# A change to a kernel

A Trainium2 kernel in Tile for eight cores. Each change is traced through the code before it is run; then its result is given, and at the end why.

## The inputs

From the reference program:

~~~python
kernel_name = 'mk_prb_d1_jaxref_r4_1b7da6'
~~~

The reference program's inputs, by name, type and shape, before any split over the cores:

~~~text
L0_attn_hidden_states: bfloat16 [1, 2048, 1024]
L0_attn_in_proj_w: bfloat16 [10304, 1024]
L0_attn_conv_weight: bfloat16 [6144, 4]
L0_attn_conv_bias: bfloat16 [6144]
L0_attn_dt_bias: bfloat16 [64]
L0_attn_A_log: bfloat16 [64]
L0_attn_D: bfloat16 [64]
L0_attn_norm_weight: bfloat16 [4096]
L0_attn_out_proj_w: bfloat16 [1024, 4096]
L0_ffn_W_base: bfloat16 [1024, 1024]
L0_ffn_b_base: bfloat16 [1024]
L0_ffn_W_router: bfloat16 [8, 1024]
L0_ffn_A: bfloat16 [8, 16, 1024]
L0_ffn_B: bfloat16 [8, 1024, 16]
~~~

## The kernel

This version passes the check below.

~~~python
import concourse.bass as bass
import concourse.tile as tile
from concourse import mybir
from concourse.masks import make_identity
BF = mybir.dt.bfloat16
F32 = mybir.dt.float32
ALU = mybir.AluOpType
ACT = mybir.ActivationFunctionType
ALL = ("core_a", "core_b", "hbm")
RG = [list(range(8))]
L = 2048
DM = 1024
W = 512
NW = L // W
T = W // 8
Q = 128
NQ = W // Q
KT = DM // 128
NT = 6
EPS = 1e-5
def input_shard_spec():
    return {
        "L0_attn_dt_bias": (ALL,),
        "L0_attn_A_log": (ALL,),
        "L0_attn_D": (ALL,),
        "L0_attn_norm_weight": (ALL,),
        "L0_attn_out_proj_w": (None, ALL),
        "L0_ffn_W_base": (None, ALL),
        "L0_ffn_B": (None, ALL, None),
    }
class Exchange:
    def __init__(self, tc):
        self.tc = tc
    def __call__(self, out, in_, stream, **pattern):
        with self.tc.collective(
            replica_groups=RG, shared_outs=[out], sems=1, stream=stream
        ) as cc:
            (recv,) = cc.sems
            inc = cc.remote_dma_broadcast_einops(out, in_, remote_sem=recv, **pattern)
            cc.wait_inc(recv, inc, acquire=[out])
def kernel(tc, ins, outs):
    nc = tc.nc
    V, S, P, PE, SP = nc.vector, nc.scalar, nc.gpsimd, nc.tensor, nc.sync
    hs = ins["L0_attn_hidden_states"]
    in_w = ins["L0_attn_in_proj_w"]
    cw, cb = ins["L0_attn_conv_weight"], ins["L0_attn_conv_bias"]
    out = outs[0]
    exchange = Exchange(tc)
    pid = SP.partition_id()
    from contextlib import ExitStack
    with ExitStack() as es:
        es.enter_context(nc.allow_low_precision("bf16 intermediates")) if hasattr(nc, "allow_low_precision") else None
        const = es.enter_context(tc.sbuf_pool(name="const", bufs=1))
        keep = es.enter_context(tc.sbuf_pool(name="keep", bufs=1))
        xnp = es.enter_context(tc.sbuf_pool(name="xnp", bufs=3))
        ps = es.enter_context(tc.psum_pool(name="ps", bufs=1))
        def bank(name, tag, dtype=F32, shape=None, bufs=1):
            return ps.tile(shape or [128, 512], dtype, name=name, tag=tag, bufs=bufs)
        ident = const.tile([128, 128], BF, name="ident")
        make_identity(nc, ident[:])
        identf = const.tile([128, 128], F32, name="identf")
        make_identity(nc, identf[:])
        tri = const.tile([128, 128], F32, name="tri")
        P.memset(tri[:], 1.0)
        P.affine_select(out=tri[:], in_=tri[:], compare_op=ALU.is_ge, fill=0.0, base=0,
                        pattern=[[1, 128]], channel_multiplier=-1)
        ones = const.tile([128, 128], BF, name="ones")
        P.memset(ones[:], 1.0 / 512.0)
        epst = const.tile([128, 1], F32, name="epst")
        V.memset(epst[:], EPS)
        onet = const.tile([128, 1], F32, name="onet")
        V.memset(onet[:], 1.0)
        wstack = ExitStack()
        wbp = wstack.enter_context(tc.sbuf_pool(name="wbp", bufs=1, side="right"))
        sstack = ExitStack()
        st = sstack.enter_context(tc.sbuf_pool(name="st", bufs=1))
        xr = []
        for q in range(2):
            t = st.tile([128, DM], BF, name=f"xr{q}")
            for j in range(2):
                SP.dma_start(out=t[64 * j:64 * j + 64, :],
                             in_=hs[0, bass.ds(pid * T + (2 * q + j) * W, T), :])
            xr.append(t)
        wdt_raw = st.tile([8, DM], BF, name="wdt_raw")
        SP.dma_start(out=wdt_raw[:], in_=in_w[bass.ds(pid * 8 + 10240, 8), :])
        raw = {}
        def load_rows(c, base):
            t = st.tile([128, DM], BF, name=f"raw{c}", tag="raw", bufs=6)
            SP.dma_start(out=t[:], in_=in_w[bass.ds(base, 128), :])
            raw[c] = t
        row_base = {c: pid * 512 + (4096 + c * 128) for c in range(4)}
        row_base[4] = pid * 128 + 8192
        row_base[5] = pid * 128 + 9216
        for c in range(4):
            row_base[6 + c] = pid * 512 + c * 128
        order = [4, 5, 0, 1, 2, 3, 6, 7, 8, 9]
        for c in order[:2]:
            load_rows(c, row_base[c])
        dtb = const.tile([128, 8], BF, name="dtb")
        SP.dma_start(out=dtb[:], in_=ins["L0_attn_dt_bias"][:].partition_broadcast(128))
        alog = const.tile([128, 8], BF, name="alog")
        SP.dma_start(out=alog[:], in_=ins["L0_attn_A_log"][:].partition_broadcast(128))
        for c in order[2:6]:
            load_rows(c, row_base[c])
        cwb = const.tile([128, NT, 4], BF, name="cwb")
        cbb = const.tile([128, NT], BF, name="cbb")
        SP.dma_start(out=cwb[:, 0:4, :], in_=cw[bass.ds(pid * 512, 512), :].rearrange("(a p) k -> p a k", p=128))
        SP.dma_start(out=cwb[:, 4, :], in_=cw[bass.ds(pid * 128 + 4096, 128), :])
        SP.dma_start(out=cwb[:, 5, :], in_=cw[bass.ds(pid * 128 + 5120, 128), :])
        SP.dma_start(out=cbb[:, 0:4], in_=cb[bass.ds(pid * 512, 512)].rearrange("(a p) -> p a", p=128))
        SP.dma_start(out=cbb[:, 4:5], in_=cb[bass.ds(pid * 128 + 4096, 128)].rearrange("(a p) -> p a", p=128))
        SP.dma_start(out=cbb[:, 5:6], in_=cb[bass.ds(pid * 128 + 5120, 128)].rearrange("(a p) -> p a", p=128))
        for c in order[6:]:
            load_rows(c, row_base[c])
        wb_raw = st.tile([128, KT, 128], BF, name="wb_raw")
        SP.dma_start(out=wb_raw[:], in_=ins["L0_ffn_W_base"][:, :].rearrange("(a p) i -> p a i", p=128))
        bm_raw = st.tile([128, 8, 16], BF, name="bm_raw")
        SP.dma_start(out=bm_raw[:], in_=ins["L0_ffn_B"][:, :, :].rearrange("e o r -> o e r"))
        a_raw = st.tile([128, DM], BF, name="a_raw")
        SP.dma_start(out=a_raw[:], in_=ins["L0_ffn_A"][:, :, :].rearrange("e r d -> (e r) d"))
        r_raw = st.tile([8, DM], BF, name="r_raw")
        SP.dma_start(out=r_raw[:], in_=ins["L0_ffn_W_router"][:, :])
        wo_raw = st.tile([128, KT, 512], BF, name="wo_raw")
        SP.dma_start(out=wo_raw[:], in_=ins["L0_attn_out_proj_w"][:, :].rearrange("(a p) i -> p a i", p=128))
        nwb = const.tile([128, 4], BF, name="nwb")
        SP.dma_start(out=nwb[:], in_=ins["L0_attn_norm_weight"][:].rearrange("(a p) -> p a", p=128))
        dsb = const.tile([128, 4], BF, name="dsb")
        for h in range(2):
            SP.dma_start(out=dsb[64 * h:64 * h + 64, :],
                         in_=ins["L0_attn_D"][:].rearrange("(j two) -> two j", two=2)[h, :].partition_broadcast(64))
        bias = wbp.tile([128, 512], BF, name="bias")
        for h in range(2):
            SP.dma_start(out=bias[64 * h:64 * h + 64, :],
                         in_=ins["L0_ffn_b_base"][512 * h:512 * h + 512].partition_broadcast(64))
        xres = wbp.tile([128, NW, 512], BF, name="xres")
        for w in range(NW):
            for h in range(2):
                SP.dma_start(out=xres[64 * h:64 * h + 64, w, :],
                             in_=hs[0, bass.ds(pid * T + w * W, T), 512 * h:512 * h + 512])
        mine = []
        xn = []
        for q in range(2):
            stats = st.tile([128, 2, 6], F32, name="stats", bufs=2)
            for j in range(2):
                V.bn_stats(stats[:, j, :], xr[q][:, 512 * j:512 * j + 512])
            mv = st.tile([128, 2], F32, name="mv", bufs=2)
            V.bn_aggr(mv[:], stats[:].rearrange("p a b -> p (a b)"))
            rs = st.tile([128, 1], F32, name="rs", bufs=2)
            S.activation(rs[:], mv[:, 1:2], ACT.Ln, bias=epst[:])
            S.activation(rs[:], rs[:], ACT.Exp, scale=-0.5)
            xq = st.tile([128, DM], BF, name="xq", bufs=2)
            V.tensor_scalar(out=xq[:], in0=xr[q][:], scalar1=mv[:, 0:1], scalar2=rs[:], op0=ALU.subtract, op1=ALU.mult)
            tp = bank("tpx", "tr", BF, [128, KT, 2, T])
            for k in range(KT):
                PE.transpose(tp[:, k, :, :].rearrange("p a b -> p (a b)"), xq[:, 128 * k:128 * k + 128], ident[:])
            m = keep.tile([128, 2, KT, T], BF, name=f"mine{q}")
            V.tensor_copy(out=m[:, 0], in_=tp[:, :, 0, :])
            S.activation(m[:, 1], tp[:, :, 1, :], ACT.Copy)
            mine.append(m)
        def gather_xn(w):
            t = xnp.tile([128, 8, KT, T], BF, name="xn", tag="xn")
            exchange(t[:], mine[w // 2][:, w % 2], "xn", repeat="R p k f -> S p R k f")
            xn.append(t)
        gather_xn(0)
        gather_xn(1)
        win = {}
        flip = [0]
        def evac(dst, src):
            flip[0] += 1
            if flip[0] % 3:
                V.tensor_copy(out=dst, in_=src)
            else:
                S.activation(dst, src, ACT.Copy)
        def transpose_rows(src_of, n, name):
            tp = bank(name, "acc", BF, [128, KT, 128], bufs=2)
            for k in range(KT):
                PE.transpose(tp[:, k, :n], src_of(k), ident[:n, :n])
            return tp
        wdt = keep.tile([128, KT, 8], BF, name="wdt")
        tp = transpose_rows(lambda k: wdt_raw[:, 128 * k:128 * k + 128], 8, "tpd")
        V.tensor_copy(out=wdt[:], in_=tp[:, :, 0:8])
        for c in order:
            tp = transpose_rows(lambda k: raw[c][:, 128 * k:128 * k + 128], 128, "tpw")
            win[c] = keep.tile([128, KT, 128], BF, name=f"win{c}")
            evac(win[c][:], tp[:])
        wbs = st.tile([128, DM + 128], BF, name="wbs")
        tp = transpose_rows(lambda k: wb_raw[:, k, :], 128, "tpb")
        evac(wbs[:, 0:DM], tp[:].rearrange("p k a -> p (k a)"))
        tp = bank("tpm", "acc", BF, [128, KT, 128], bufs=2)
        PE.transpose(tp[:, 0, :], bm_raw[:].rearrange("p e r -> p (e r)"), ident[:])
        evac(wbs[:, DM:DM + 128], tp[:, 0, :])
        wb = wbp.tile([128, 8, DM + 128], BF, name="wb")
        exchange(wb[:], wbs[:], "w", repeat="R p f -> S p R f")
        gather_xn(2)
        nw = const.tile([128, 4], F32, name="nw")
        V.tensor_copy(out=nw[:], in_=nwb[:])
        wos = st.tile([128, 4, DM], BF, name="wos")
        for i in range(4):
            tp = transpose_rows(lambda k: wo_raw[:, k, 128 * i:128 * i + 128], 128, "tpo")
            V.tensor_scalar(out=wos[:, i, :], in0=tp[:].rearrange("p k a -> p (k a)"), scalar1=nw[:, i:i + 1],
                            scalar2=None, op0=ALU.mult)
        wo = keep.tile([128, 8, 4, DM], BF, name="wo")
        exchange(wo[:], wos[:], "w", repeat="R p i f -> S p R i f")
        av = const.tile([128, 8], F32, name="av")
        S.activation(av[:], alog[:], ACT.Exp)
        V.tensor_scalar(out=av[:], in0=av[:], scalar1=-1.0, scalar2=None, op0=ALU.mult)
        cwf = const.tile([128, NT, 4], F32, name="cwf")
        V.tensor_copy(out=cwf[:], in_=cwb[:])
        cbf = const.tile([128, NT], F32, name="cbf")
        V.tensor_copy(out=cbf[:], in_=cbb[:])
        dsf = const.tile([128, 4], F32, name="dsf")
        V.tensor_copy(out=dsf[:], in_=dsb[:])
        dtbf = const.tile([128, 8], F32, name="dtbf")
        V.tensor_copy(out=dtbf[:], in_=dtb[:])
        art = st.tile([128, KT, 136], BF, name="art")
        tp = transpose_rows(lambda k: a_raw[:, 128 * k:128 * k + 128], 128, "tpa")
        evac(art[:, :, 0:128], tp[:])
        tp = transpose_rows(lambda k: r_raw[:, 128 * k:128 * k + 128], 8, "tpr")
        V.tensor_copy(out=art[:, :, 128:136], in_=tp[:, :, 0:8])
        hwt = []
        for q in range(2):
            hp = bank("hp", "misc", F32, [128, 136])
            for k in range(KT):
                for j in range(2):
                    PE.matmul(hp[64 * j:64 * j + 64, :], mine[q][:, j, k, :], art[:, k, :],
                              start=(k == 0), stop=(k == KT - 1))
            lg = st.tile([128, 8], F32, name="lg", bufs=2)
            V.tensor_copy(out=lg[:], in_=hp[:, 128:136])
            m8 = st.tile([128, 8], F32, name="m8", bufs=2)
            V.max(out=m8[:], in_=lg[:])
            nm = st.tile([128, 1], F32, name="nm", bufs=2)
            V.tensor_scalar(out=nm[:], in0=m8[:, 0:1], scalar1=-1.0, scalar2=None, op0=ALU.mult)
            ex = st.tile([128, 9], F32, name="ex", bufs=2)
            S.activation(ex[:, 0:8], lg[:], ACT.Exp, bias=nm[:])
            S.activation(ex[:, 8:9], m8[:, 1:2], ACT.Exp, bias=nm[:])
            den = st.tile([128, 1], F32, name="den", bufs=2)
            V.tensor_scalar(out=den[:], in0=ex[:, 8:9], scalar1=1.0, scalar2=0.5, op0=ALU.add, op1=ALU.mult)
            V.reciprocal(den[:], den[:])
            wt = st.tile([128, 8], F32, name="wt", bufs=2)
            V.scalar_tensor_tensor(out=wt[:], in0=lg[:], scalar=m8[:, 1:2], in1=ex[:, 0:8], op0=ALU.is_ge, op1=ALU.mult)
            V.tensor_scalar(out=wt[:], in0=wt[:], scalar1=den[:], scalar2=None, op0=ALU.mult)
            hw = st.tile([128, 8, 16], BF, name="hw", bufs=2)
            V.tensor_tensor(out=hw[:], in0=hp[:, 0:128].rearrange("p (e r) -> p e r", e=8),
                            in1=wt[:].unsqueeze(2).to_broadcast([128, 8, 16]), op=ALU.mult)
            tp = bank("tph", "tr", BF, [128, 128])
            PE.transpose(tp[:], hw[:].rearrange("p e r -> p (e r)"), ident[:])
            t = wbp.tile([128, 2, T], BF, name=f"hwt{q}")
            V.tensor_copy(out=t[:].rearrange("p a b -> p (a b)"), in_=tp[:])
            hwt.append(t)
        sstack.close()
        wa = es.enter_context(tc.sbuf_pool(name="wa", bufs=2, reuse_waits="tile"))
        carry = const.tile([128, NT, 3], BF, name="carry")
        V.memset(carry[:], 0.0)
        dram = es.enter_context(tc.tile_pool(name="dram", bufs=2, space=bass.MemoryType.DRAM))
        conv_out = {}
        gates = {}
        scal = {}
        def proj(w, c):
            acc = bank("acc", "acc", bufs=2)
            for k in range(KT):
                PE.matmul(acc[:], win[c][:, k, :], xn[w][:, :, k, :], start=(k == 0), stop=(k == KT - 1))
            return acc
        def do_dt(w):
            dp = bank("dp", "misc", F32, [128, NQ, 8])
            for j in range(NQ):
                for k in range(KT):
                    for r in range(2):
                        PE.matmul(dp[64 * r:64 * r + 64, j, :], xn[w][:, 2 * j + r, k, :], wdt[:, k, :],
                                  start=(k == 0), stop=(k == KT - 1))
            z = wa.tile([128, NQ, 8], F32, name="z")
            V.tensor_tensor(out=z[:], in0=dp[:], in1=dtbf[:].unsqueeze(1).to_broadcast([128, NQ, 8]), op=ALU.add)
            e = wa.tile([128, NQ, 8], F32, name="ze")
            S.activation(e[:], z[:], ACT.Abs)
            S.activation(e[:], e[:], ACT.Exp, scale=-1.0)
            S.activation(e[:], e[:], ACT.Ln, bias=onet[:])
            dt = wa.tile([128, NQ, 8], F32, name="dt")
            V.scalar_tensor_tensor(out=dt[:], in0=z[:], scalar=0.0, in1=e[:], op0=ALU.max, op1=ALU.add)
            da = wa.tile([128, NQ, 8], F32, name="da")
            V.tensor_tensor(out=da[:], in0=dt[:], in1=av[:].unsqueeze(1).to_broadcast([128, NQ, 8]), op=ALU.mult)
            cp = bank("cp", "misc", F32, [128, NQ * 8])
            PE.matmul(cp[:], tri[:], da[:].rearrange("p a b -> p (a b)"), start=True, stop=True)
            cum = wa.tile([128, NQ * 8], F32, name="cum")
            V.tensor_copy(out=cum[:], in_=cp[:])
            ct = bank("ct", "misc", F32, [NQ * 8, 128])
            PE.transpose(ct[:], cum[:], identf[:])
            cts = wa.tile([NQ * 8, 128], F32, name="cts")
            V.tensor_copy(out=cts[:], in_=ct[:])
            dr = dram.tile([NQ * 8, 128], F32, name="dr")
            SP.dma_start(out=dr[:], in_=cts[:])
            scal[w] = (dt, cum, dr)
        def do_conv(w):
            t = wa.tile([128, NT, W], BF, name="cv")
            conv_out[w] = t
            for c in (4, 5, 0, 1, 2, 3):
                acc = proj(w, c)
                h = wa.tile([128, 3 + W], BF, name="h", bufs=3)
                V.tensor_copy(out=h[:, 0:3], in_=carry[:, c, :])
                S.activation(h[:, 3:], acc[:], ACT.Copy)
                pr = wa.tile([128, 4, W], BF, name="pr")
                S.activation(pr[:, 3, :], acc[:], ACT.Identity, scale=cwf[:, c, 3:4])
                for k in range(3):
                    V.tensor_scalar(out=pr[:, k, :], in0=h[:, k:k + W], scalar1=cwf[:, c, k:k + 1], scalar2=None,
                                    op0=ALU.mult)
                V.tensor_copy(out=carry[:, c, :], in_=h[:, W:W + 3])
                V.tensor_tensor(out=pr[:, 0:2, :], in0=pr[:, 0:2, :], in1=pr[:, 2:4, :], op=ALU.add)
                V.tensor_tensor(out=pr[:, 0, :], in0=pr[:, 0, :], in1=pr[:, 1, :], op=ALU.add)
                S.activation(t[:, c, :], pr[:, 0, :], ACT.Silu, bias=cbf[:, c:c + 1])
        def do_gate(w):
            g = wa.tile([128, 4, W], BF, name="sg", bufs=1)
            gates[w] = g
            for c in range(4):
                acc = proj(w, 6 + c)
                S.activation(g[:, c, :], acc[:], ACT.Silu)
        do_dt(0)
        do_conv(0)
        do_gate(0)
        ffn = []
        xb = wbp.tile([128, NW, 512], F32, name="xb") if False else None
        for w in range(NW):
            fp = bank("fp", "fin")
            m = mine[w // 2]
            for k in range(KT + 1):
                for h in range(2):
                    if k < KT:
                        lhs = m[:, w % 2, k, :]
                        rhs = wb[:, k, 512 * h:512 * h + 512]
                    else:
                        lhs = hwt[w // 2][:, w % 2, :]
                        rhs = wb[:, 4 * h:4 * h + 4, DM:DM + 128]
                    PE.matmul(fp[64 * h:64 * h + 64, :], lhs, rhs, start=(k == 0), stop=(k == KT))
            f = keep.tile([128, 512], F32, name=f"ffn{w}")
            V.tensor_tensor(out=f[:], in0=fp[:], in1=xres[:, w, :], op=ALU.add)
            P.tensor_tensor(out=f[:], in0=f[:], in1=bias[:], op=ALU.add)
            ffn.append(f)
        wstack.close()
        wb2 = es.enter_context(tc.sbuf_pool(name="wb2", bufs=2, reuse_waits="tile"))
        state = {}
        def do_scan(w):
            dt, cum, dr = scal[w]
            cv = conv_out[w]
            send = wb2.tile([128, 8, 4, T], BF, name="send", bufs=1)
            for half in range(2):
                y = wb2.tile([128, 4, 256], BF, name="y", bufs=1)
                ysq = wb2.tile([128, 4, 256], BF, name="ysq", bufs=1)
                for jj in range(2):
                    j = 2 * half + jj
                    t0 = j * Q
                    sl = slice(t0, t0 + Q)
                    cumb = wa.tile([128, 8, Q], F32, name="cumb")
                    SP.dma_start(out=cumb[:], in_=dr[8 * j:8 * j + 8, :].partition_broadcast(128))
                    eb = wb2.tile([128, 8, Q], BF, name="eb", bufs=1)
                    S.activation(eb[:], cumb[:], ACT.Exp)
                    P.tensor_tensor(out=cumb[:], in0=cumb[:],
                                    in1=cum[:, 8 * j:8 * j + 8].unsqueeze(2).to_broadcast([128, 8, Q]), op=ALU.subtract)
                    P.affine_select(out=cumb[:], in_=cumb[:], compare_op=ALU.is_ge, fill=-1.0e30, base=0,
                                    pattern=[[0, 8], [1, Q]], channel_multiplier=-1)
                    E = wb2.tile([128, 8, Q], BF, name="E")
                    S.activation(E[:], cumb[:], ACT.Exp)
                    tp = bank("tps", "tr", BF, [128, 5, 128])
                    for c in range(5):
                        PE.transpose(tp[:, c, :], cv[:, c, sl], ident[:])
                    xdt = wb2.tile([128, 8, 64], BF, name="xdt")
                    V.tensor_tensor(out=xdt[:], in0=tp[:, 0:4, :].rearrange("p a (b c) -> p (a b) c", b=2),
                                    in1=dt[:, j, :].unsqueeze(2).to_broadcast([128, 8, 64]), op=ALU.mult)
                    bt = wb2.tile([128, 128], BF, name="bt")
                    S.activation(bt[:], tp[:, 4, :], ACT.Copy)
                    cbp = bank("cbp", "misc", F32, [128, 128])
                    PE.matmul(cbp[:], cv[:, 4, sl], cv[:, 5, sl], start=True, stop=True)
                    cbs = wb2.tile([128, 128], BF, name="cbs")
                    V.tensor_copy(out=cbs[:], in_=cbp[:])
                    M = wb2.tile([128, 8, Q], BF, name="M")
                    V.tensor_tensor(out=M[:], in0=E[:], in1=cbs[:].unsqueeze(1).to_broadcast([128, 8, Q]), op=ALU.mult)
                    first = (w == 0 and j == 0)
                    last = (w == NW - 1 and j == NQ - 1)
                    if not first:
                        ce = wb2.tile([128, 8, Q], BF, name="ce")
                        V.tensor_tensor(out=ce[:], in0=eb[:], in1=cv[:, 5, sl].unsqueeze(1).to_broadcast([128, 8, Q]),
                                        op=ALU.mult)
                    yp = bank("yp", "Y", F32, [128, 4, Q])
                    for p4 in range(4):
                        for hh in range(2):
                            h = 2 * p4 + hh
                            PE.matmul(yp[64 * hh:64 * hh + 64, p4, :], xdt[:, h, :], M[:, h, :], start=True, stop=first)
                        if not first:
                            for hh in range(2):
                                h = 2 * p4 + hh
                                PE.matmul(yp[64 * hh:64 * hh + 64, p4, :], state["bf"][:, h, :], ce[:, h, :],
                                          start=False, stop=True)
                    if not last:
                        xw = wb2.tile([128, 8, 64], BF, name="xw")
                        V.tensor_tensor(out=xw[:], in0=xdt[:], in1=E[:, :, Q - 1:Q].to_broadcast([128, 8, 64]), op=ALU.mult)
                        sp = bank("sp", "S", F32, [128, 8, 64])
                        PE.matmul(sp[:].rearrange("p a b -> p (a b)"), bt[:], xw[:].rearrange("p a b -> p (a b)"),
                                  start=True, stop=True)
                        sn = wb2.tile([128, 8, 64], F32, name="sn")
                        if first:
                            V.tensor_copy(out=sn[:], in_=sp[:])
                        else:
                            P.tensor_tensor(out=sn[:], in0=state["f"][:], in1=eb[:, :, Q - 1:Q].to_broadcast([128, 8, 64]),
                                            op=ALU.mult)
                            V.tensor_tensor(out=sn[:], in0=sn[:], in1=sp[:], op=ALU.add)
                        sb = wb2.tile([128, 8, 64], BF, name="sb")
                        V.tensor_copy(out=sb[:], in_=sn[:])
                        state["f"], state["bf"] = sn, sb
                    for p4 in range(4):
                        V.scalar_tensor_tensor(out=y[:, p4, jj * Q:jj * Q + Q], in0=cv[:, p4, sl], scalar=dsf[:, p4:p4 + 1],
                                               in1=yp[:, p4, :], op0=ALU.mult, op1=ALU.add)
                    S.activation(ysq[:, :, jj * Q:jj * Q + Q], y[:, :, jj * Q:jj * Q + Q], ACT.Square)
                vp = bank("vp", "var", F32, [128, 256])
                for p4 in range(4):
                    PE.matmul(vp[:], ones[:], ysq[:, p4, :], start=(p4 == 0), stop=(p4 == 3))
                rf = wb2.tile([128, 256], F32, name="rf", bufs=1)
                S.activation(rf[:], vp[:], ACT.Ln, bias=epst[:])
                rb = wb2.tile([128, 256], BF, name="rb", bufs=1)
                S.activation(rb[:], rf[:], ACT.Exp, scale=-0.5)
                V.tensor_tensor(out=y[:], in0=y[:], in1=gates[w][:, :, 256 * half:256 * half + 256], op=ALU.mult)
                V.tensor_tensor(out=send[:, 4 * half:4 * half + 4, :, :].rearrange("p s i t -> p i s t"),
                                in0=y[:].rearrange("p i (s t) -> p i s t", s=4),
                                in1=rb[:].rearrange("p (s t) -> p s t", s=4).unsqueeze(1).to_broadcast([128, 4, 4, T]),
                                op=ALU.mult)
            recv = wb2.tile([128, 8, 4, T], BF, name="recv")
            exchange(recv[:], send[:], "y", rearrange="R p S i t -> S p R i t")
            return recv
        def do_final(w, recv):
            fp = bank("fo", "fin")
            for r in range(8):
                for i in range(4):
                    for h in range(2):
                        PE.matmul(fp[64 * h:64 * h + 64, :], recv[:, r, i, :], wo[:, r, i, 512 * h:512 * h + 512],
                                  start=(r == 0 and i == 0), stop=(r == 7 and i == 3))
            o = wb2.tile([128, 512], BF, name="o")
            V.tensor_tensor(out=o[:], in0=fp[:], in1=ffn[w][:], op=ALU.add)
            g = xnp.tile([128, 8, 512], BF, name="og", tag="xn")
            exchange(g[:], o[:], "o", repeat="R p f -> S p R f")
            for h in range(2):
                SP.dma_start(
                    out=out[0, w * W:(w + 1) * W, 512 * h:512 * h + 512].rearrange("(r t) c -> t r c", r=8),
                    in_=g[64 * h:64 * h + 64, :, :])
        recvs = {}
        for w in range(NW):
            recvs[w] = do_scan(w)
            if w == 0:
                gather_xn(3)
            if w + 1 < NW:
                do_dt(w + 1)
                do_conv(w + 1)
                do_gate(w + 1)
            if w >= 1:
                do_final(w - 1, recvs[w - 1])
        do_final(NW - 1, recvs[NW - 1])
~~~

## The check

Each version is built for the chip and then run in the instruction-level simulator with its race detector on. The run must end, and the outputs must be finite and agree with the reference within bounds. A version can fail by a data race, a semaphore race, a deadlock, NaN or inf, wrong values, a read of memory that it has not written, or a refusal by the build. The simulator fills memory that was never written with NaN and refuses most reads of bytes that still belong to an earlier tile. Tile gives a tile its slot at its first write; tiles of one tag take their slots in the order in which the code first writes them, while other ready work may be reordered; a deadlock over slots is found when the kernel is built.

## Change 1, to the kernel above

~~~diff
--- before.py
+++ after.py
@@ -18,6 +18,7 @@
 KT = DM // 128
 NT = 6
 EPS = 1e-5
+NSEM = 4 + 1 + 4 + 4 + 4
 def input_shard_spec():
     return {
         "L0_attn_dt_bias": (ALL,),
@@ -28,16 +29,6 @@
         "L0_ffn_W_base": (None, ALL),
         "L0_ffn_B": (None, ALL, None),
     }
-class Exchange:
-    def __init__(self, tc):
-        self.tc = tc
-    def __call__(self, out, in_, stream, **pattern):
-        with self.tc.collective(
-            replica_groups=RG, shared_outs=[out], sems=1, stream=stream
-        ) as cc:
-            (recv,) = cc.sems
-            inc = cc.remote_dma_broadcast_einops(out, in_, remote_sem=recv, **pattern)
-            cc.wait_inc(recv, inc, acquire=[out])
 def kernel(tc, ins, outs):
     nc = tc.nc
     V, S, P, PE, SP = nc.vector, nc.scalar, nc.gpsimd, nc.tensor, nc.sync
@@ -45,14 +36,15 @@
     in_w = ins["L0_attn_in_proj_w"]
     cw, cb = ins["L0_attn_conv_weight"], ins["L0_attn_conv_bias"]
     out = outs[0]
-    exchange = Exchange(tc)
     pid = SP.partition_id()
     from contextlib import ExitStack
     with ExitStack() as es:
         es.enter_context(nc.allow_low_precision("bf16 intermediates")) if hasattr(nc, "allow_low_precision") else None
         const = es.enter_context(tc.sbuf_pool(name="const", bufs=1))
         keep = es.enter_context(tc.sbuf_pool(name="keep", bufs=1))
-        xnp = es.enter_context(tc.sbuf_pool(name="xnp", bufs=3))
+        xn = [keep.tile([128, 8, KT, T], BF, name=f"xn{w}") for w in range(NW)]
+        wo = keep.tile([128, 8, 4, DM], BF, name="wo")
+        recv = [keep.tile([128, 8, 4, T], BF, name=f"recv{w}") for w in range(NW)]
         ps = es.enter_context(tc.psum_pool(name="ps", bufs=1))
         def bank(name, tag, dtype=F32, shape=None, bufs=1):
             return ps.tile(shape or [128, 512], dtype, name=name, tag=tag, bufs=bufs)
@@ -72,6 +64,15 @@
         V.memset(onet[:], 1.0)
         wstack = ExitStack()
         wbp = wstack.enter_context(tc.sbuf_pool(name="wbp", bufs=1, side="right"))
+        wb = wbp.tile([128, 8, DM + 128], BF, name="wb")
+        cc = es.enter_context(tc.collective(
+            replica_groups=RG, sems=NSEM,
+            shared_outs=[t[:] for t in (*xn, *recv, wo, wb)]))
+        free_sems = list(cc.sems)
+        def exchange(out, in_, **pattern):
+            sem = free_sems.pop(0)
+            inc = cc.remote_dma_broadcast_einops(out, in_, remote_sem=sem, **pattern)
+            cc.wait_inc(sem, inc, acquire=[out])
         sstack = ExitStack()
         st = sstack.enter_context(tc.sbuf_pool(name="st", bufs=1))
         xr = []
@@ -85,7 +86,7 @@
         SP.dma_start(out=wdt_raw[:], in_=in_w[bass.ds(pid * 8 + 10240, 8), :])
         raw = {}
         def load_rows(c, base):
-            t = st.tile([128, DM], BF, name=f"raw{c}", tag="raw", bufs=6)
+            t = st.tile([128, DM], BF, name=f"raw{c}", tag="raw", bufs=5)
             SP.dma_start(out=t[:], in_=in_w[bass.ds(base, 128), :])
             raw[c] = t
         row_base = {c: pid * 512 + (4096 + c * 128) for c in range(4)}
@@ -120,8 +121,11 @@
         SP.dma_start(out=a_raw[:], in_=ins["L0_ffn_A"][:, :, :].rearrange("e r d -> (e r) d"))
         r_raw = st.tile([8, DM], BF, name="r_raw")
         SP.dma_start(out=r_raw[:], in_=ins["L0_ffn_W_router"][:, :])
-        wo_raw = st.tile([128, KT, 512], BF, name="wo_raw")
-        SP.dma_start(out=wo_raw[:], in_=ins["L0_attn_out_proj_w"][:, :].rearrange("(a p) i -> p a i", p=128))
+        wo_raw = []
+        for i in range(4):
+            t = st.tile([128, KT, 128], BF, name=f"wo_raw{i}", tag="raw", bufs=5)
+            SP.dma_start(out=t[:], in_=ins["L0_attn_out_proj_w"][:, 128 * i:128 * i + 128].rearrange("(a p) i -> p a i", p=128))
+            wo_raw.append(t)
         nwb = const.tile([128, 4], BF, name="nwb")
         SP.dma_start(out=nwb[:], in_=ins["L0_attn_norm_weight"][:].rearrange("(a p) -> p a", p=128))
         dsb = const.tile([128, 4], BF, name="dsb")
@@ -138,7 +142,6 @@
                 SP.dma_start(out=xres[64 * h:64 * h + 64, w, :],
                              in_=hs[0, bass.ds(pid * T + w * W, T), 512 * h:512 * h + 512])
         mine = []
-        xn = []
         for q in range(2):
             stats = st.tile([128, 2, 6], F32, name="stats", bufs=2)
             for j in range(2):
@@ -148,19 +151,17 @@
             rs = st.tile([128, 1], F32, name="rs", bufs=2)
             S.activation(rs[:], mv[:, 1:2], ACT.Ln, bias=epst[:])
             S.activation(rs[:], rs[:], ACT.Exp, scale=-0.5)
-            xq = st.tile([128, DM], BF, name="xq", bufs=2)
+            xq = xr[q]
             V.tensor_scalar(out=xq[:], in0=xr[q][:], scalar1=mv[:, 0:1], scalar2=rs[:], op0=ALU.subtract, op1=ALU.mult)
             tp = bank("tpx", "tr", BF, [128, KT, 2, T])
             for k in range(KT):
                 PE.transpose(tp[:, k, :, :].rearrange("p a b -> p (a b)"), xq[:, 128 * k:128 * k + 128], ident[:])
-            m = keep.tile([128, 2, KT, T], BF, name=f"mine{q}")
+            m = wbp.tile([128, 2, KT, T], BF, name=f"mine{q}")
             V.tensor_copy(out=m[:, 0], in_=tp[:, :, 0, :])
             S.activation(m[:, 1], tp[:, :, 1, :], ACT.Copy)
             mine.append(m)
         def gather_xn(w):
-            t = xnp.tile([128, 8, KT, T], BF, name="xn", tag="xn")
-            exchange(t[:], mine[w // 2][:, w % 2], "xn", repeat="R p k f -> S p R k f")
-            xn.append(t)
+            exchange(xn[w][:], mine[w // 2][:, w % 2], repeat="R p k f -> S p R k f")
         gather_xn(0)
         gather_xn(1)
         win = {}
@@ -189,18 +190,17 @@
         tp = bank("tpm", "acc", BF, [128, KT, 128], bufs=2)
         PE.transpose(tp[:, 0, :], bm_raw[:].rearrange("p e r -> p (e r)"), ident[:])
         evac(wbs[:, DM:DM + 128], tp[:, 0, :])
-        wb = wbp.tile([128, 8, DM + 128], BF, name="wb")
-        exchange(wb[:], wbs[:], "w", repeat="R p f -> S p R f")
+        exchange(wb[:], wbs[:], repeat="R p f -> S p R f")
         gather_xn(2)
+        gather_xn(3)
         nw = const.tile([128, 4], F32, name="nw")
         V.tensor_copy(out=nw[:], in_=nwb[:])
         wos = st.tile([128, 4, DM], BF, name="wos")
         for i in range(4):
-            tp = transpose_rows(lambda k: wo_raw[:, k, 128 * i:128 * i + 128], 128, "tpo")
+            tp = transpose_rows(lambda k: wo_raw[i][:, k, :], 128, "tpo")
             V.tensor_scalar(out=wos[:, i, :], in0=tp[:].rearrange("p k a -> p (k a)"), scalar1=nw[:, i:i + 1],
                             scalar2=None, op0=ALU.mult)
-        wo = keep.tile([128, 8, 4, DM], BF, name="wo")
-        exchange(wo[:], wos[:], "w", repeat="R p i f -> S p R i f")
+            exchange(wo[:, :, i, :], wos[:, i, :], repeat="R p f -> S p R f")
         av = const.tile([128, 8], F32, name="av")
         S.activation(av[:], alog[:], ACT.Exp)
         V.tensor_scalar(out=av[:], in0=av[:], scalar1=-1.0, scalar2=None, op0=ALU.mult)
@@ -249,12 +249,11 @@
             hwt.append(t)
         sstack.close()
         wa = es.enter_context(tc.sbuf_pool(name="wa", bufs=2, reuse_waits="tile"))
+        EXPS, SILU = "natural_log_exp_and_others", "silu_and_others"
         carry = const.tile([128, NT, 3], BF, name="carry")
-        V.memset(carry[:], 0.0)
+        P.memset(carry[:], 0.0)
         dram = es.enter_context(tc.tile_pool(name="dram", bufs=2, space=bass.MemoryType.DRAM))
-        conv_out = {}
-        gates = {}
-        scal = {}
+        conv_out, pend, gates, scal = {}, {}, {}, {}
         def proj(w, c):
             acc = bank("acc", "acc", bufs=2)
             for k in range(KT):
@@ -288,34 +287,40 @@
             dr = dram.tile([NQ * 8, 128], F32, name="dr")
             SP.dma_start(out=dr[:], in_=cts[:])
             scal[w] = (dt, cum, dr)
-        def do_conv(w):
-            t = wa.tile([128, NT, W], BF, name="cv")
-            conv_out[w] = t
-            for c in (4, 5, 0, 1, 2, 3):
-                acc = proj(w, c)
-                h = wa.tile([128, 3 + W], BF, name="h", bufs=3)
-                V.tensor_copy(out=h[:, 0:3], in_=carry[:, c, :])
-                S.activation(h[:, 3:], acc[:], ACT.Copy)
-                pr = wa.tile([128, 4, W], BF, name="pr")
-                S.activation(pr[:, 3, :], acc[:], ACT.Identity, scale=cwf[:, c, 3:4])
-                for k in range(3):
-                    V.tensor_scalar(out=pr[:, k, :], in0=h[:, k:k + W], scalar1=cwf[:, c, k:k + 1], scalar2=None,
-                                    op0=ALU.mult)
-                V.tensor_copy(out=carry[:, c, :], in_=h[:, W:W + 3])
-                V.tensor_tensor(out=pr[:, 0:2, :], in0=pr[:, 0:2, :], in1=pr[:, 2:4, :], op=ALU.add)
-                V.tensor_tensor(out=pr[:, 0, :], in0=pr[:, 0, :], in1=pr[:, 1, :], op=ALU.add)
-                S.activation(t[:, c, :], pr[:, 0, :], ACT.Silu, bias=cbf[:, c:c + 1])
-        def do_gate(w):
-            g = wa.tile([128, 4, W], BF, name="sg", bufs=1)
-            gates[w] = g
-            for c in range(4):
-                acc = proj(w, 6 + c)
-                S.activation(g[:, c, :], acc[:], ACT.Silu)
+        def unit(w, c):
+            if w not in conv_out:
+                conv_out[w] = wa.tile([128, NT, W], BF, name="cv")
+                pend[w] = {}
+            acc = proj(w, c)
+            h = wa.tile([128, 3 + W], BF, name="h", bufs=2)
+            P.tensor_copy(out=h[:, 0:3], in_=carry[:, c, :])
+            S.activation(h[:, 3:], acc[:], ACT.Copy)
+            pr = wa.tile([128, 4, W], BF, name="pr")
+            S.activation(pr[:, 3, :], acc[:], ACT.Identity, scale=cwf[:, c, 3:4])
+            P.tensor_copy(out=carry[:, c, :], in_=h[:, W:W + 3])
+            for k in range(3):
+                V.tensor_scalar(out=pr[:, k, :], in0=h[:, k:k + W], scalar1=cwf[:, c, k:k + 1], scalar2=None,
+                                op0=ALU.mult)
+            V.tensor_tensor(out=pr[:, 0:2, :], in0=pr[:, 0:2, :], in1=pr[:, 2:4, :], op=ALU.add)
+            V.tensor_tensor(out=conv_out[w][:, c, :], in0=pr[:, 0, :], in1=pr[:, 1, :], op=ALU.add)
+        def silu(w, c):
+            t = conv_out[w]
+            S.activation(t[:, c, :], t[:, c, :], ACT.Silu, bias=cbf[:, c:c + 1])
+        def gate_raw(w, c):
+            if w not in gates:
+                gates[w] = wa.tile([128, 4, W], BF, name="sg", bufs=1)
+            acc = proj(w, 6 + c)
+            S.activation(gates[w][:, c, :], acc[:], ACT.Copy)
+        manual = es.enter_context(tc.manual_schedule(engines={mybir.EngineType.Activation}))
         do_dt(0)
-        do_conv(0)
-        do_gate(0)
+        S.preload_act_table_set(SILU)
+        for n, c in enumerate((4, 5, 0, 1, 2, 3)):
+            unit(0, c)
+            if n:
+                silu(0, (4, 5, 0, 1, 2, 3)[n - 1])
+        silu(0, 3)
+        S.preload_act_table_set(EXPS)
         ffn = []
-        xb = wbp.tile([128, NW, 512], F32, name="xb") if False else None
         for w in range(NW):
             fp = bank("fp", "fin")
             m = mine[w // 2]
@@ -328,123 +333,170 @@
                         lhs = hwt[w // 2][:, w % 2, :]
                         rhs = wb[:, 4 * h:4 * h + 4, DM:DM + 128]
                     PE.matmul(fp[64 * h:64 * h + 64, :], lhs, rhs, start=(k == 0), stop=(k == KT))
-            f = keep.tile([128, 512], F32, name=f"ffn{w}")
-            V.tensor_tensor(out=f[:], in0=fp[:], in1=xres[:, w, :], op=ALU.add)
-            P.tensor_tensor(out=f[:], in0=f[:], in1=bias[:], op=ALU.add)
+            f32 = wbp.tile([128, 512], F32, name="f32", bufs=1)
+            V.tensor_tensor(out=f32[:], in0=fp[:], in1=xres[:, w, :], op=ALU.add)
+            f = keep.tile([128, 512], BF, name=f"ffn{w}")
+            P.tensor_tensor(out=f[:], in0=f32[:], in1=bias[:], op=ALU.add)
             ffn.append(f)
         wstack.close()
         wb2 = es.enter_context(tc.sbuf_pool(name="wb2", bufs=2, reuse_waits="tile"))
         state = {}
-        def do_scan(w):
+        sends = {}
+        ready = {}
+        def prep(w, j):
             dt, cum, dr = scal[w]
             cv = conv_out[w]
-            send = wb2.tile([128, 8, 4, T], BF, name="send", bufs=1)
-            for half in range(2):
-                y = wb2.tile([128, 4, 256], BF, name="y", bufs=1)
-                ysq = wb2.tile([128, 4, 256], BF, name="ysq", bufs=1)
-                for jj in range(2):
-                    j = 2 * half + jj
-                    t0 = j * Q
-                    sl = slice(t0, t0 + Q)
-                    cumb = wa.tile([128, 8, Q], F32, name="cumb")
-                    SP.dma_start(out=cumb[:], in_=dr[8 * j:8 * j + 8, :].partition_broadcast(128))
-                    eb = wb2.tile([128, 8, Q], BF, name="eb", bufs=1)
-                    S.activation(eb[:], cumb[:], ACT.Exp)
-                    P.tensor_tensor(out=cumb[:], in0=cumb[:],
-                                    in1=cum[:, 8 * j:8 * j + 8].unsqueeze(2).to_broadcast([128, 8, Q]), op=ALU.subtract)
-                    P.affine_select(out=cumb[:], in_=cumb[:], compare_op=ALU.is_ge, fill=-1.0e30, base=0,
-                                    pattern=[[0, 8], [1, Q]], channel_multiplier=-1)
-                    E = wb2.tile([128, 8, Q], BF, name="E")
-                    S.activation(E[:], cumb[:], ACT.Exp)
-                    tp = bank("tps", "tr", BF, [128, 5, 128])
-                    for c in range(5):
-                        PE.transpose(tp[:, c, :], cv[:, c, sl], ident[:])
-                    xdt = wb2.tile([128, 8, 64], BF, name="xdt")
-                    V.tensor_tensor(out=xdt[:], in0=tp[:, 0:4, :].rearrange("p a (b c) -> p (a b) c", b=2),
-                                    in1=dt[:, j, :].unsqueeze(2).to_broadcast([128, 8, 64]), op=ALU.mult)
-                    bt = wb2.tile([128, 128], BF, name="bt")
-                    S.activation(bt[:], tp[:, 4, :], ACT.Copy)
-                    cbp = bank("cbp", "misc", F32, [128, 128])
-                    PE.matmul(cbp[:], cv[:, 4, sl], cv[:, 5, sl], start=True, stop=True)
-                    cbs = wb2.tile([128, 128], BF, name="cbs")
-                    V.tensor_copy(out=cbs[:], in_=cbp[:])
-                    M = wb2.tile([128, 8, Q], BF, name="M")
-                    V.tensor_tensor(out=M[:], in0=E[:], in1=cbs[:].unsqueeze(1).to_broadcast([128, 8, Q]), op=ALU.mult)
-                    first = (w == 0 and j == 0)
-                    last = (w == NW - 1 and j == NQ - 1)
-                    if not first:
-                        ce = wb2.tile([128, 8, Q], BF, name="ce")
-                        V.tensor_tensor(out=ce[:], in0=eb[:], in1=cv[:, 5, sl].unsqueeze(1).to_broadcast([128, 8, Q]),
-                                        op=ALU.mult)
-                    yp = bank("yp", "Y", F32, [128, 4, Q])
-                    for p4 in range(4):
-                        for hh in range(2):
-                            h = 2 * p4 + hh
-                            PE.matmul(yp[64 * hh:64 * hh + 64, p4, :], xdt[:, h, :], M[:, h, :], start=True, stop=first)
-                        if not first:
-                            for hh in range(2):
-                                h = 2 * p4 + hh
-                                PE.matmul(yp[64 * hh:64 * hh + 64, p4, :], state["bf"][:, h, :], ce[:, h, :],
-                                          start=False, stop=True)
-                    if not last:
-                        xw = wb2.tile([128, 8, 64], BF, name="xw")
-                        V.tensor_tensor(out=xw[:], in0=xdt[:], in1=E[:, :, Q - 1:Q].to_broadcast([128, 8, 64]), op=ALU.mult)
-                        sp = bank("sp", "S", F32, [128, 8, 64])
-                        PE.matmul(sp[:].rearrange("p a b -> p (a b)"), bt[:], xw[:].rearrange("p a b -> p (a b)"),
-                                  start=True, stop=True)
-                        sn = wb2.tile([128, 8, 64], F32, name="sn")
-                        if first:
-                            V.tensor_copy(out=sn[:], in_=sp[:])
-                        else:
-                            P.tensor_tensor(out=sn[:], in0=state["f"][:], in1=eb[:, :, Q - 1:Q].to_broadcast([128, 8, 64]),
-                                            op=ALU.mult)
-                            V.tensor_tensor(out=sn[:], in0=sn[:], in1=sp[:], op=ALU.add)
-                        sb = wb2.tile([128, 8, 64], BF, name="sb")
-                        V.tensor_copy(out=sb[:], in_=sn[:])
-                        state["f"], state["bf"] = sn, sb
-                    for p4 in range(4):
-                        V.scalar_tensor_tensor(out=y[:, p4, jj * Q:jj * Q + Q], in0=cv[:, p4, sl], scalar=dsf[:, p4:p4 + 1],
-                                               in1=yp[:, p4, :], op0=ALU.mult, op1=ALU.add)
-                    S.activation(ysq[:, :, jj * Q:jj * Q + Q], y[:, :, jj * Q:jj * Q + Q], ACT.Square)
-                vp = bank("vp", "var", F32, [128, 256])
-                for p4 in range(4):
-                    PE.matmul(vp[:], ones[:], ysq[:, p4, :], start=(p4 == 0), stop=(p4 == 3))
-                rf = wb2.tile([128, 256], F32, name="rf", bufs=1)
-                S.activation(rf[:], vp[:], ACT.Ln, bias=epst[:])
-                rb = wb2.tile([128, 256], BF, name="rb", bufs=1)
-                S.activation(rb[:], rf[:], ACT.Exp, scale=-0.5)
-                V.tensor_tensor(out=y[:], in0=y[:], in1=gates[w][:, :, 256 * half:256 * half + 256], op=ALU.mult)
-                V.tensor_tensor(out=send[:, 4 * half:4 * half + 4, :, :].rearrange("p s i t -> p i s t"),
-                                in0=y[:].rearrange("p i (s t) -> p i s t", s=4),
-                                in1=rb[:].rearrange("p (s t) -> p s t", s=4).unsqueeze(1).to_broadcast([128, 4, 4, T]),
+            t0 = j * Q
+            sl = slice(t0, t0 + Q)
+            cumb = wa.tile([128, 8, Q], F32, name="cumb")
+            SP.dma_start(out=cumb[:], in_=dr[8 * j:8 * j + 8, :].partition_broadcast(128))
+            eb = wb2.tile([128, 8, Q], BF, name="eb")
+            S.activation(eb[:], cumb[:], ACT.Exp)
+            P.tensor_tensor(out=cumb[:], in0=cumb[:],
+                            in1=cum[:, 8 * j:8 * j + 8].unsqueeze(2).to_broadcast([128, 8, Q]), op=ALU.subtract)
+            P.affine_select(out=cumb[:], in_=cumb[:], compare_op=ALU.is_ge, fill=-1.0e30, base=0,
+                            pattern=[[0, 8], [1, Q]], channel_multiplier=-1)
+            E = wb2.tile([128, 8, Q], BF, name="E")
+            S.activation(E[:], cumb[:], ACT.Exp)
+            dx = wb2.tile([128, 4, Q], BF, name="dx", bufs=1)
+            for p4 in range(4):
+                P.tensor_scalar(out=dx[:, p4, :], in0=cv[:, p4, sl], scalar1=dsf[:, p4:p4 + 1], scalar2=0.0,
+                                op0=ALU.mult, op1=ALU.add)
+            tp = bank("tps", "tr", BF, [128, 5, 128])
+            for c in range(5):
+                PE.transpose(tp[:, c, :], cv[:, c, sl], ident[:])
+            xdt = wb2.tile([128, 8, 64], BF, name="xdt")
+            V.tensor_tensor(out=xdt[:], in0=tp[:, 0:4, :].rearrange("p a (b c) -> p (a b) c", b=2),
+                            in1=dt[:, j, :].unsqueeze(2).to_broadcast([128, 8, 64]), op=ALU.mult)
+            bt = wb2.tile([128, 128], BF, name="bt")
+            S.activation(bt[:], tp[:, 4, :], ACT.Copy)
+            cbp = bank("cbp", "misc", F32, [128, 128])
+            PE.matmul(cbp[:], cv[:, 4, sl], cv[:, 5, sl], start=True, stop=True)
+            cbs = wb2.tile([128, 128], BF, name="cbs")
+            S.activation(cbs[:], cbp[:], ACT.Copy)
+            first = (w == 0 and j == 0)
+            last = (w == NW - 1 and j == NQ - 1)
+            ce = xw = None
+            if not first:
+                ce = wb2.tile([128, 8, Q], BF, name="ce", bufs=1)
+                V.tensor_tensor(out=ce[:], in0=eb[:], in1=cv[:, 5, sl].unsqueeze(1).to_broadcast([128, 8, Q]),
                                 op=ALU.mult)
-            recv = wb2.tile([128, 8, 4, T], BF, name="recv")
-            exchange(recv[:], send[:], "y", rearrange="R p S i t -> S p R i t")
-            return recv
-        def do_final(w, recv):
+            if not last:
+                xw = wb2.tile([128, 8, 64], BF, name="xw")
+                V.tensor_tensor(out=xw[:], in0=xdt[:], in1=E[:, :, Q - 1:Q].to_broadcast([128, 8, 64]), op=ALU.mult)
+            M = E
+            V.tensor_tensor(out=M[:], in0=E[:], in1=cbs[:].unsqueeze(1).to_broadcast([128, 8, Q]), op=ALU.mult)
+            ready[w, j] = (eb, dx, xdt, bt, M, ce, xw)
+        def main(w, j):
+            eb, dx, xdt, bt, M, ce, xw = ready.pop((w, j))
+            first, last = ce is None, xw is None
+            half, jj = j // 2, j % 2
+            if j == 0:
+                sends[w] = wb2.tile([128, 8, 4, T], BF, name="send", bufs=1)
+            if jj == 0:
+                state["y"] = wb2.tile([128, 4, 256], BF, name="y", bufs=1)
+                state["ysq"] = wb2.tile([128, 4, 256], BF, name="ysq", bufs=1)
+            y, ysq = state["y"], state["ysq"]
+            yp = bank("yp", "Y", F32, [128, 4, Q])
+            for p4 in range(4):
+                for hh in range(2):
+                    h = 2 * p4 + hh
+                    PE.matmul(yp[64 * hh:64 * hh + 64, p4, :], xdt[:, h, :], M[:, h, :], start=True, stop=first)
+                if not first:
+                    for hh in range(2):
+                        h = 2 * p4 + hh
+                        PE.matmul(yp[64 * hh:64 * hh + 64, p4, :], state["bf"][:, h, :], ce[:, h, :],
+                                  start=False, stop=True)
+            if not last:
+                sp = bank("sp", "S", F32, [128, 8, 64])
+                PE.matmul(sp[:].rearrange("p a b -> p (a b)"), bt[:], xw[:].rearrange("p a b -> p (a b)"),
+                          start=True, stop=True)
+                if first:
+                    sn = state["f"] = wb2.tile([128, 8, 64], F32, name="sn", bufs=1)
+                    V.tensor_copy(out=sn[:], in_=sp[:])
+                else:
+                    sn = state["f"]
+                    P.tensor_tensor(out=sn[:], in0=sn[:], in1=eb[:, :, Q - 1:Q].to_broadcast([128, 8, 64]), op=ALU.mult)
+                    V.tensor_tensor(out=sn[:], in0=sn[:], in1=sp[:], op=ALU.add)
+                sb = wb2.tile([128, 8, 64], BF, name="sb")
+                V.tensor_copy(out=sb[:], in_=sn[:])
+                state["bf"] = sb
+            ysl = slice(jj * Q, jj * Q + Q)
+            V.tensor_tensor(out=y[:, :, ysl], in0=yp[:], in1=dx[:], op=ALU.add)
+        def square(w, j):
+            ysl = slice((j % 2) * Q, (j % 2) * Q + Q)
+            S.activation(state["ysq"][:, :, ysl], state["y"][:, :, ysl], ACT.Square)
+        def post(w, half):
+            y, ysq, send = state["y"], state["ysq"], sends[w]
+            vp = bank("vp", "var", F32, [128, 256])
+            for p4 in range(4):
+                PE.matmul(vp[:], ones[:], ysq[:, p4, :], start=(p4 == 0), stop=(p4 == 3))
+            rf = wb2.tile([128, 256], F32, name="rf", bufs=1)
+            S.activation(rf[:], vp[:], ACT.Ln, bias=epst[:])
+            rb = wb2.tile([128, 256], BF, name="rb", bufs=1)
+            S.activation(rb[:], rf[:], ACT.Exp, scale=-0.5)
+            V.tensor_tensor(out=y[:], in0=y[:], in1=gates[w][:, :, 256 * half:256 * half + 256], op=ALU.mult)
+            V.tensor_tensor(out=send[:, 4 * half:4 * half + 4, :, :].rearrange("p s i t -> p i s t"),
+                            in0=y[:].rearrange("p i (s t) -> p i s t", s=4),
+                            in1=rb[:].rearrange("p (s t) -> p s t", s=4).unsqueeze(1).to_broadcast([128, 4, 4, T]),
+                            op=ALU.mult)
+            if half == 1:
+                exchange(recv[w][:], send[:], rearrange="R p S i t -> S p R i t")
+        def do_final(w):
             fp = bank("fo", "fin")
             for r in range(8):
                 for i in range(4):
                     for h in range(2):
-                        PE.matmul(fp[64 * h:64 * h + 64, :], recv[:, r, i, :], wo[:, r, i, 512 * h:512 * h + 512],
+                        PE.matmul(fp[64 * h:64 * h + 64, :], recv[w][:, r, i, :], wo[:, r, i, 512 * h:512 * h + 512],
                                   start=(r == 0 and i == 0), stop=(r == 7 and i == 3))
-            o = wb2.tile([128, 512], BF, name="o")
+            o = wb2.tile([128, 512], BF, name="o", bufs=1)
             V.tensor_tensor(out=o[:], in0=fp[:], in1=ffn[w][:], op=ALU.add)
-            g = xnp.tile([128, 8, 512], BF, name="og", tag="xn")
-            exchange(g[:], o[:], "o", repeat="R p f -> S p R f")
+            g = xn[w][:].rearrange("p r k t -> p r (k t)")
+            exchange(g, o[:], repeat="R p f -> S p R f")
             for h in range(2):
                 SP.dma_start(
                     out=out[0, w * W:(w + 1) * W, 512 * h:512 * h + 512].rearrange("(r t) c -> t r c", r=8),
                     in_=g[64 * h:64 * h + 64, :, :])
-        recvs = {}
+        prep(0, 0)
         for w in range(NW):
-            recvs[w] = do_scan(w)
-            if w == 0:
-                gather_xn(3)
-            if w + 1 < NW:
-                do_dt(w + 1)
-                do_conv(w + 1)
-                do_gate(w + 1)
+            more = w + 1 < NW
+            for j in range(NQ):
+                if j == 0 and more:
+                    do_dt(w + 1)
+                if j < NQ - 1:
+                    prep(w, j + 1)
+                if j == 2:
+                    post(w, 0)
+                main(w, j)
+                if j == 0:
+                    if more:
+                        unit(w + 1, 4)
+                        unit(w + 1, 5)
+                    gate_raw(w, 0)
+                    gate_raw(w, 1)
+                elif j == 1:
+                    if more:
+                        unit(w + 1, 0)
+                        unit(w + 1, 1)
+                    gate_raw(w, 2)
+                    gate_raw(w, 3)
+                    S.preload_act_table_set(SILU)
+                    S.activation(gates[w][:], gates[w][:], ACT.Silu)
+                    if more:
+                        for c in (4, 5, 0, 1):
+                            silu(w + 1, c)
+                    S.preload_act_table_set(EXPS)
+                elif j == 2 and more:
+                    unit(w + 1, 2)
+                    unit(w + 1, 3)
+                    S.preload_act_table_set(SILU)
+                    silu(w + 1, 2)
+                    silu(w + 1, 3)
+                    S.preload_act_table_set(EXPS)
+                elif j == 3 and more:
+                    prep(w + 1, 0)
+                square(w, j)
+            post(w, 1)
             if w >= 1:
-                do_final(w - 1, recvs[w - 1])
-        do_final(NW - 1, recvs[NW - 1])
+                do_final(w - 1)
+        do_final(NW - 1)
~~~

### Trace

1. Hunks in order.
 - `NSEM = 4 + 1 + 4 + 4 + 4`, which is 17; class `Exchange` goes. One collective `cc` opens on `es`, with `shared_outs` xn[0..3], recv[0..3], wo, wb, and a semaphore popped per exchange.
 - `xnp` goes; xn, wo, recv become single `keep` tiles; wb and `mine` live in `wbp`.
 - Tag "raw" has 5 slots, now also holding four `wo_raw` tiles. `xq = xr[q]` is in place.
 - wo is sent in four slices; `gather_xn(3)` moves early.
 - `do_conv`/`do_gate` split into `unit`, `silu`, `gate_raw`. ACT is under `manual_schedule`, with table preloads.
 - ffn becomes bf16 via `f32`. `do_scan` splits into `prep`, `main`, `square`, `post`; `dx`, `ce`, `sn` have bufs=1; `M = E`.
 - `do_final` gathers into `xn[w]` instead of a fresh `og`.

2. Semaphore count. Calls: gather_xn four, wb one, wo four, recv four, final four: 17 pops from 17. Each semaphore receives one exchange and has one wait. No increment of another exchange can meet that wait, and 17 is far below 256 per core.

3. Does the final gather overwrite xn[w] on a peer still reading it? The per-exchange collective with its handshake is gone, so order must come from data. Core A writes core B's xn[w] by `exchange(g, o[:], ...)`. `o` needs `fp`, which reads `recv[w][:, r, i, :]` for r=0..7, so A has waited for B's send(w). B's send comes from `post(w, 1)`. On B, xn[w] is read by `do_dt(w)`, six `proj(w, c)` in `unit`, and four in `gate_raw`. The gates feed `y*gates[w]`, after a Silu over the whole tile that needs all four. Channels 0-3 feed xdt and dx, 4 and 5 feed cbp; dt and cum feed xdt and E. Every read therefore precedes B's send by dependencies, and the arrival semaphore carries that to A. This holds for w=0, a middle w and w=3. FFN reads `mine`, not xn.

4. Is the earlier content of xn[w] settled too? B's proj follows its wait for all eight parts, and that precedes send(w). The view `p r k t -> p r (k t)` is 8 by 512, and R selects the same slot. The output DMA reads g, and nothing writes xn[w] later. recv[w] is separate per window. wb and each wo slice are written once.

5. wb is freed by `wstack.close()` while `cc` remains open. Its only remote writes are waited for by the one wb exchange before FFN reads it, so no peer writes those bytes afterwards. If the builder tied release of a shared output to the collective's end, wb2 would wait for ever. The lines that would decide that are not printed. As memory use, the order is sound.

6. Slots of "raw": fourteen tiles through five slots, each 2048 bytes. Loads run 4,5,0,1,2,3,6..9, then wo_raw0..3; transposes consume in the same order. wo_raw0 needs the sixth tile released; no raw transpose needs a later wo_raw. The lambda over i is called at once. No cycle.

7. Does `dx` with bufs=1 deadlock? `prep(w, j+1)` writes dx before `main(w, j)` reads the old one. At w=0, j=0: dx(1) on Pool waits for y(0)'s add on VectorE. That add needs yp(0), made from xdt(0), M(0), both of prep(0,0). At j=1, yp also needs ce(1) and state["bf"] of main(0); ce(2) on VectorE waits for yp(1)'s matmuls. None of these needs dx(j+1) or ce(j+1). Pool, VectorE and PE are not manual, so main's ready work may overtake. ACT is in code order: its prep items eb, E, bt, cbs depend on cumb, affine_select, tps, cbp, none on dx or ce. cumb, eb, E, xdt, xw, bt, cbs have two slots, and item j-1 is finished by main(j-1). The cycle does not form.

8. Other ACT order. `post(w, 0)` at j=2 follows `square(w, 1)`. It takes the old state["y"] because main(w,2) allocates the new one afterwards. Gates are raw at j=0 and j=1, Silu at j=1, read at j=2. sg (one slot) for w+1 starts after post(w,1). Conv Silus of w+1: 4,5,0,1 at j=1, 2,3 at j=2; prep(w+1,0) at j=3. For w=0 the loop handles 4,5,0,1,2 and `silu(0, 3)` the last. At w=3 no unit runs; gates still do. No ACT item waits for a later ACT item.

9. `M = E`: xw reads E's last column before M overwrites it, and the tracker keeps that order. eb is retained for the sn update. sn in place: Pool multiplies, VectorE adds sp, sb copies; ready tuples hold the right eb. At the last chunk xw is None, and no sp is made. y equals yp plus D times cv, as before up to bf16 rounding of dx.

10. Operands. New Pool work (carry copies, dx, carry memset) touches SBUF only. `V.tensor_tensor(out=y..., in0=yp, in1=dx)` has one PSUM input. yp's start flags are unchanged: each p4 pair finishes before the next p4 clears its bank bits. Natural-log-exp covers Exp and Ln; the Trainium skill's ScalarE page says cheap functions fill every set and that the back end loads a set before any activation needing one, so Silu after its preload is safe too.

11. Space, per partition. keep: 32768+65536+16384+128+20480+4096=139392. const 1536+608=2144. Base 141536. wbp: 1024+4096+18432+4096+512+2048=30208. st is about 36.7 thousand: total near 208.5 thousand. wa: 1280+1024+2112+8192+12288+4096+8192=37184, giving 208928 with wbp. wb2: send 4096, eb 4096, E 4096, dx 1024, xdt 2048, bt 512, cbs 512, ce 2048, xw 2048, sn 2048, sb 2048, y 2048, ysq 2048, rf 1024, rb 512, o 1024 = 31232, giving 209952. The SBUF page gives 208 KiB usable, 212992; it fits by 3040.

12. In-place xq: statistics read xr before, each element is written where it was read, and xres is loaded separately. wbs, wos and mine are written fully before their sends. PSUM tags keep their bank counts.

13. Weighing: no fault followed to an end. The residual risks are the wb release under an open collective (deadlock) and the thin space margin. The riskiest access is the final gather into xn[w]; the matmuls over all eight `recv[w][:, r, i, :]` order it after every peer's reads. The forecast is a pass.

Verdict before the run: it passes the check (chance of passing: 75 in 100).

### Result

The version passed the check.

## Why change 1 passed

A near version was refused by the build:

~~~text
ValueError: Not enough space for pool "st" with 49.8125 kb per partition, max_allocated=0 in MemoryType.SB. There was 40.125 kb per partition left
Pool allocated at kernel.py:90
~~~

From that version to this one:

~~~diff
--- before.py
+++ after.py
@@ -87,5 +87,5 @@
         raw = {}
         def load_rows(c, base):
-            t = st.tile([128, DM], BF, name=f"raw{c}", tag="raw", bufs=6)
+            t = st.tile([128, DM], BF, name=f"raw{c}", tag="raw", bufs=5)
             SP.dma_start(out=t[:], in_=in_w[bass.ds(base, 128), :])
             raw[c] = t
@@ -122,6 +122,9 @@
         r_raw = st.tile([8, DM], BF, name="r_raw")
         SP.dma_start(out=r_raw[:], in_=ins["L0_ffn_W_router"][:, :])
-        wo_raw = st.tile([128, KT, 512], BF, name="wo_raw")
-        SP.dma_start(out=wo_raw[:], in_=ins["L0_attn_out_proj_w"][:, :].rearrange("(a p) i -> p a i", p=128))
+        wo_raw = []
+        for i in range(4):
+            t = st.tile([128, KT, 128], BF, name=f"wo_raw{i}", tag="raw", bufs=5)
+            SP.dma_start(out=t[:], in_=ins["L0_attn_out_proj_w"][:, 128 * i:128 * i + 128].rearrange("(a p) i -> p a i", p=128))
+            wo_raw.append(t)
         nwb = const.tile([128, 4], BF, name="nwb")
         SP.dma_start(out=nwb[:], in_=ins["L0_attn_norm_weight"][:].rearrange("(a p) -> p a", p=128))
@@ -149,5 +152,5 @@
             S.activation(rs[:], mv[:, 1:2], ACT.Ln, bias=epst[:])
             S.activation(rs[:], rs[:], ACT.Exp, scale=-0.5)
-            xq = st.tile([128, DM], BF, name="xq", bufs=2)
+            xq = xr[q]
             V.tensor_scalar(out=xq[:], in0=xr[q][:], scalar1=mv[:, 0:1], scalar2=rs[:], op0=ALU.subtract, op1=ALU.mult)
             tp = bank("tpx", "tr", BF, [128, KT, 2, T])
@@ -195,5 +198,5 @@
         wos = st.tile([128, 4, DM], BF, name="wos")
         for i in range(4):
-            tp = transpose_rows(lambda k: wo_raw[:, k, 128 * i:128 * i + 128], 128, "tpo")
+            tp = transpose_rows(lambda k: wo_raw[i][:, k, :], 128, "tpo")
             V.tensor_scalar(out=wos[:, i, :], in0=tp[:].rearrange("p k a -> p (k a)"), scalar1=nw[:, i:i + 1],
                             scalar2=None, op0=ALU.mult)
@@ -372,6 +375,4 @@
             cbs = wb2.tile([128, 128], BF, name="cbs")
             S.activation(cbs[:], cbp[:], ACT.Copy)
-            M = wb2.tile([128, 8, Q], BF, name="M", bufs=1)
-            V.tensor_tensor(out=M[:], in0=E[:], in1=cbs[:].unsqueeze(1).to_broadcast([128, 8, Q]), op=ALU.mult)
             first = (w == 0 and j == 0)
             last = (w == NW - 1 and j == NQ - 1)
@@ -384,4 +385,6 @@
                 xw = wb2.tile([128, 8, 64], BF, name="xw")
                 V.tensor_tensor(out=xw[:], in0=xdt[:], in1=E[:, :, Q - 1:Q].to_broadcast([128, 8, 64]), op=ALU.mult)
+            M = E
+            V.tensor_tensor(out=M[:], in0=E[:], in1=cbs[:].unsqueeze(1).to_broadcast([128, 8, Q]), op=ALU.mult)
             ready[w, j] = (eb, dx, xdt, bt, M, ce, xw)
         def main(w, j):
@@ -447,5 +450,5 @@
                         PE.matmul(fp[64 * h:64 * h + 64, :], recv[w][:, r, i, :], wo[:, r, i, 512 * h:512 * h + 512],
                                   start=(r == 0 and i == 0), stop=(r == 7 and i == 3))
-            o = wb2.tile([128, 512], BF, name="o")
+            o = wb2.tile([128, 512], BF, name="o", bufs=1)
             V.tensor_tensor(out=o[:], in0=fp[:], in1=ffn[w][:], op=ALU.add)
             g = xn[w][:].rearrange("p r k t -> p r (k t)")
~~~

The tightest place is SBUF space, and lines of the change keep it inside.

Recounted with small tiles padded to 32 bytes, the near version's "st" pool is 51008 bytes, exactly the message's 49.8125 kb. At that point const (2144), keep (139392) and wbp (30208) hold 171744 bytes; the message leaves 40.125 kb, or 41088.

Three edits cut the pool. "raw" with `bufs=5` saves 2048. Four `wo_raw` slices sharing that tag save 8192, which `wo_raw[i][:, k, :]` then reads. `xq = xr[q]` saves 4096. That gives 36672 bytes, 4416 under the space left.

The later pools matter too. `M = E` saves 2048 and `o` with `bufs=1` saves 1024, leaving wb2 at 31232. Without them wb2 would be 34304 and the total 213024, 192 above the 212832 the message implies; not run, since the build stopped at "st". `M = E` stays correct because the moved line lets `xw` read `E[:, :, Q - 1:Q]` before M overwrites it.

The rule, that pools alive together must fit the partition, comes from the message; the SBUF page gives only about 208 KiB.

Reuse of `xn[w]` is ordered by data: `fp` reads all eight parts of `recv[w]`, and each peer sends its part after its last read of `xn[w]`.

On a chip. No chip run of this version is shown, and a pass in the simulator leaves that open.

The trace in hindsight. The forecast was right. Step 11 decided the risk the near version exposes, and step 3 the remote reuse of xn. One false number in step 11: "212992; it fits by 3040". The message's 40.125 kb left beside 171744 bytes implies 212832, so the margin is 2880. Its pool sums recount correctly, and "about 36.7 thousand" for st is 36672.

Step 5 rested on left-out lines about when a shared output may be released; the pass settles that the build accepts `wstack.close()` under the open collective. The space doubt is settled as well. Steps 6 and 7 hold: neither the "raw" slots nor `dx` closes a cycle.

To carry over. When a change makes gathered buffers permanent and shrinks scratch pools to pay for it, add up in bytes every set of pools alive together. Where one tile takes over another's bytes, check that the old value's last read comes first.
